# Q and V projections moved from four-term F32R split products to single fp32 matmuls on unsplit activations and weights

A Trainium2 kernel in raw Bass, reviewed for correctness before it was run.

## The reference

~~~python
import numpy as np
import jax
import jax.numpy as jnp
def _softmax(x, axis=-1):
    return jax.nn.softmax(x, axis=axis)
def _gelu(x):
    return jax.nn.gelu(x, approximate=True)
def _silu(x):
    return jax.nn.silu(x)
def _sigmoid(x):
    return jax.nn.sigmoid(x)
def _layernorm(x, axis=-1, eps=1e-05):
    m = jnp.mean(x, axis=axis, keepdims=True)
    v = jnp.var(x, axis=axis, keepdims=True)
    return (x - m) / jnp.sqrt(v + eps)
def _scatter_add(tgt, idx, src, axis=0):
    return tgt.at[idx].add(src)
def _segment_sum(src, seg, n):
    return jax.ops.segment_sum(src, seg, n)
kernel_name = 'mk_seq_preln_d1_jaxref_r4_537309'
def setup_inputs(seed: int=0):
    np.random.seed(seed)
    _w = jnp.asarray
    def _L0_attn_setup():
        import jax, jax.numpy as jnp
        import numpy as np
        B, T, E, H = (2, 512, 256, 16)
        D = E // H
        key = jax.random.key(seed)
        k = jax.random.split(key, 6)
        return {'x': jax.random.normal(k[0], (B, T, E), dtype=jnp.float32), 'w_att_val': jax.random.normal(k[1], (H, D, D), dtype=jnp.float32) * (6.0 / D) ** 0.5, 'wv_w': jax.random.normal(k[2], (E, E), dtype=jnp.float32) * E ** (-0.5), 'wv_b': jnp.zeros((E,), dtype=jnp.float32), 'out_w': jax.random.normal(k[3], (E, E), dtype=jnp.float32) * E ** (-0.5), 'out_b': jnp.zeros((E,), dtype=jnp.float32)}
    _L0_attn_in = _L0_attn_setup()
    def _L0_ffn_setup():
        import jax, jax.numpy as jnp
        import numpy as np
        BLOCK = 16
        _GRID = jnp.array([0.0, 0.5, 1.0, 1.5, 2.0, 3.0, 4.0, 6.0], dtype=jnp.float32)
        _MID = jnp.array([0.25, 0.75, 1.25, 1.75, 2.5, 3.5, 5.0], dtype=jnp.float32)
        def fp4_quant_dequant(x):
            shape = x.shape
            xb = x.reshape(shape[:-1] + (shape[-1] // BLOCK, BLOCK))
            scale = jnp.max(jnp.abs(xb), axis=-1, keepdims=True) / 6.0
            scale = jnp.maximum(scale, jnp.float32(1e-12))
            xn = xb / scale
            idx = jnp.searchsorted(_MID, jnp.abs(xn))
            q = _GRID[idx] * jnp.sign(xn) * scale
            return q.reshape(shape)
        def fp4_linear(x, w):
            xq = fp4_quant_dequant(x)
            wq = fp4_quant_dequant(w)
            return jnp.einsum('bsk,nk->bsn', xq, wq)
        key = jax.random.key(seed)
        k1, k2, k3, k4 = jax.random.split(key, 4)
        H, I = (256, 704)
        x = jax.random.normal(k1, (4, 1024, H), dtype=jnp.float32)
        w_gate = jax.random.normal(k2, (I, H), dtype=jnp.float32) * 0.02
        w_up = jax.random.normal(k3, (I, H), dtype=jnp.float32) * 0.02
        w_down = jax.random.normal(k4, (H, I), dtype=jnp.float32) * 0.02
        return {'x': x, 'w_gate': w_gate, 'w_up': w_up, 'w_down': w_down}
    _L0_ffn_in = _L0_ffn_setup()
    _d = {'L0_attn_x': _L0_attn_in['x'], 'L0_attn_w_att_val': _L0_attn_in['w_att_val'], 'L0_attn_wv_w': _L0_attn_in['wv_w'], 'L0_attn_wv_b': _L0_attn_in['wv_b'], 'L0_attn_out_w': _L0_attn_in['out_w'], 'L0_attn_out_b': _L0_attn_in['out_b'], 'L0_ffn_w_gate': _L0_ffn_in['w_gate'], 'L0_ffn_w_up': _L0_ffn_in['w_up'], 'L0_ffn_w_down': _L0_ffn_in['w_down']}
    _x0 = _d['L0_attn_x']
    _d['L0_attn_x'] = jax.random.normal(jax.random.fold_in(jax.random.key(seed), 1), (16, 512, 256), dtype=_x0.dtype)
    del _x0
    return _d
def reference(L0_attn_x, L0_attn_w_att_val, L0_attn_wv_w, L0_attn_wv_b, L0_attn_out_w, L0_attn_out_b, L0_ffn_w_gate, L0_ffn_w_up, L0_ffn_w_down):
    def _L0_attn_ref(x, w_att_val, wv_w, wv_b, out_w, out_b):
        import jax, jax.numpy as jnp
        import numpy as np
        B, T, E, H = (2, 512, 256, 16)
        D = E // H
        b, t, e = x.shape
        h, d, _ = w_att_val.shape
        x_h = x.reshape(b, t, h, d).transpose(0, 2, 1, 3)
        xw = jnp.einsum('bhtd,hde->bhte', x_h, w_att_val)
        att = jnp.einsum('bhte,bhse->bhts', xw, x_h) / jnp.sqrt(jnp.asarray(d, x.dtype))
        att = jax.nn.softmax(att, axis=-1)
        vx = x @ wv_w.T + wv_b
        vx = vx.reshape(b, t, h, d).transpose(0, 2, 1, 3)
        o = jnp.einsum('bhts,bhsd->bhtd', att, vx)
        o = o.transpose(0, 2, 1, 3).reshape(b, t, e)
        return o @ out_w.T + out_b
    def _L0_ffn_ref(x, w_gate, w_up, w_down):
        import jax, jax.numpy as jnp
        import numpy as np
        BLOCK = 16
        _GRID = jnp.array([0.0, 0.5, 1.0, 1.5, 2.0, 3.0, 4.0, 6.0], dtype=jnp.float32)
        _MID = jnp.array([0.25, 0.75, 1.25, 1.75, 2.5, 3.5, 5.0], dtype=jnp.float32)
        def fp4_quant_dequant(x):
            shape = x.shape
            xb = x.reshape(shape[:-1] + (shape[-1] // BLOCK, BLOCK))
            scale = jnp.max(jnp.abs(xb), axis=-1, keepdims=True) / 6.0
            scale = jnp.maximum(scale, jnp.float32(1e-12))
            xn = xb / scale
            idx = jnp.searchsorted(_MID, jnp.abs(xn))
            q = _GRID[idx] * jnp.sign(xn) * scale
            return q.reshape(shape)
        def fp4_linear(x, w):
            xq = fp4_quant_dequant(x)
            wq = fp4_quant_dequant(w)
            return jnp.einsum('bsk,nk->bsn', xq, wq)
        gate = fp4_linear(x, w_gate)
        y = fp4_linear(x, w_up)
        h = jax.nn.silu(gate) * y
        return fp4_linear(h, w_down)
    x = L0_attn_x
    x = x + _L0_attn_ref(_layernorm(x, axis=-1), L0_attn_w_att_val, L0_attn_wv_w, L0_attn_wv_b, L0_attn_out_w, L0_attn_out_b)
    x = x + _L0_ffn_ref(_layernorm(x, axis=-1), L0_ffn_w_gate, L0_ffn_w_up, L0_ffn_w_down)
    return x
_drawn_inputs = setup_inputs
def setup_inputs(seed=0):
    import zlib
    import numpy as np
    out = dict(_drawn_inputs(seed))
    spreads = {'L0_attn_wv_b': (0.0, 0.1), 'L0_attn_out_b': (0.0, 0.1)}
    factors = {}
    for name, (base, spread) in spreads.items():
        noise = np.random.default_rng([zlib.crc32(name.encode()), seed]).standard_normal(out[name].shape)
        drawn = base * np.exp(spread * noise) if base else spread * noise
        out[name] = jnp.asarray(drawn.astype(out[name].dtype))
    for name, factor in factors.items():
        out[name] = (out[name] * factor).astype(out[name].dtype)
    return out
~~~

## The kernel before

This version passed the check below.

Parts that the change does not touch are left out, as marked.

~~~python
import concourse.bass as bass
from concourse import mybir
from contextlib import ExitStack
F32 = mybir.dt.float32
F32R = mybir.dt.float32r
ALU = mybir.AluOpType
ACT = mybir.ActivationFunctionType
AX = mybir.AxisListType
P = 128
B, T, E = 16, 512, 256
H, D = 16, 16
I = 704
TT = T // P
TILES = B * TT
HALVES = E // P
HH = H // HALVES
QUAD = 4
QUADS = H // QUAD
PAIRS = 2
ROWS = 2
BLK = 16
VW = 32
KM = 4 * D
STORES = (4 + 2) * 16
FK = [(k * P, min(P, I - k * P)) for k in range((I + P - 1) // P)]
CH = I // 2
SHIFT_MIN = 2.0 ** 22 + 2
TIE_DOWN = 1.0 - 2.0 ** -22
SCALE_MIN = 1e-12
EPS = 1e-5
# ... lines 31 to 34 left out
def normalized(dve, xn_row, x_row, mean, rstd):
    return dve.tensor_scalar(xn_row.rearrange("p (a d h) -> p a d h", d=D, h=HH),
                             x_row.rearrange("p o (a h d) -> p (o a) d h", d=D, h=HH),
                             mean, rstd, ALU.subtract, ALU.mult)
def wait(eng, semaphore, count):
    if not (isinstance(count, int) and count <= 0):
        eng.wait_ge(semaphore, count)
# ... lines 42 to 49 left out
def build(nc, x, w_att, wv_w, wv_b, out_w, out_b, w_gate, w_up, w_down, out):
    def dram(name, shape, dt):
        return nc.dram_tensor(name, shape, dt, kind="Internal").ap()
# ... lines 53 to 58 left out
    with whole:
        def sb(name, shape, dt=F32, ctx=whole):
            return ctx.enter_context(nc.sbuf_tensor(name, shape, dt))
# ... lines 62 to 69 left out
        v_dense = sb("v_dense", [P, TT, E])
        stats = sb("stats", [P, TT, 6])
        mean_var = sb("mean_var", [P, TT, 2])
        rstd = sb("rstd", [P, TT])
        sems = {n: whole.enter_context(nc.semaphore(n)) for n in
                ("bn_done", "mv_done", "rstd_base", "rstd_done", "xn_done", "xh_done", "qh_done",
                 "stored0", "stored1")}
        with ExitStack() as prep:
            tiles = dict(
                qw_high=sb("qw_high", [P, HALVES, P], F32R, prep),
                qw_low=sb("qw_low", [P, HALVES, P], F32R, prep),
                vw_high=sb("vw_high", [P, HALVES, E], F32R, prep),
                vw_low=sb("vw_low", [P, HALVES, E], F32R, prep),
                v_bias=sb("v_bias", [P, E], F32, prep),
                xn=xn, splits=splits, v_dense=v_dense, stats=stats, mean_var=mean_var, rstd=rstd,
                minus_half=minus_half, eps=eps, ident=ident, x_all=x_all, out_T=out_T, out_bias=out_bias,
                x_rows=x_rows, q_rows=q_rows, gate_up_kept=gate_up_kept, down_kept=down_kept, sems=sems,
            )
            with ExitStack() as ctx:
                first_block(nc, ctx, x, w_att, wv_w, wv_b, out_w, out_b, w_gate, w_up, w_down, **tiles)
            with ExitStack() as ctx:
                attention_block(nc, ctx, x, max_rows, **tiles)
        with ExitStack() as ctx:
            ffn_block(nc, ctx, x_all, ident, minus_half, eps, *ffn_weights(xn, splits), out)
def ffn_weights(xn, splits):
    flat = splits[:, :, :, :].rearrange("p k a t -> p (k a t)").bitcast(F32)
    n = HALVES * 2 * I
    full = I // P
    down = [flat[:, n + k * E:n + (k + 1) * E] for k in range(full)] + [xn[:, k, :] for k in range(len(FK) - full)]
    return flat[:, 0:n].rearrange("p (a c) -> p a c", a=HALVES), down
def first_block(nc, ctx, x, w_att, wv_w, wv_b, out_w, out_b, w_gate, w_up, w_down,
                xn, splits, v_dense, stats, mean_var, rstd, minus_half, eps, ident, x_all, out_T, out_bias,
                x_rows, q_rows, gate_up_kept, down_kept, sems, qw_high, qw_low, vw_high, vw_low, v_bias):
    def sb(name, shape, dt=F32):
        return ctx.enter_context(nc.sbuf_tensor(name, shape, dt))
    def pb(name, shape):
        return ctx.enter_context(nc.psum_tensor(name, shape, F32))
    def sem(name):
        return ctx.enter_context(nc.semaphore(name))
    NGU = 2 * I // P
    SPLIT, REST = I // P, I % P
    FULL = I // P
# ... lines 112 to 115 left out
    dn_units = sb("dn_units", [P, HALVES, I])
    dn_mag = sb("dn_mag", [P, HALVES, I])
    scale = sb("scale", [P, (NGU * E + HALVES * I) // BLK])
    inverse = sb("inverse", [P, (NGU * E + HALVES * I) // BLK])
    gate_up_T = sb("gate_up_T", [P, HALVES, 2 * I])
    down_T = sb("down_T", [P, len(FK), E])
    vw = sb("vw", [P, HALVES, E])
    ow = sb("ow", [P, HALVES, E])
    vw_dh = sb("vw_dh", [P, HALVES, E])
    vw_T = sb("vw_T", [P, HALVES, E])
    qw = sb("qw", [P, HALVES, P])
    turn_bank = [pb(f"turn_bank{k}", [P, 4, P]) for k in range(2)]
    x_bank = [pb(f"x_half{a}", [P, T]) for a in range(HALVES)]
    q_bank = [pb(f"q_half{a}", [P, T]) for a in range(HALVES)]
    v_bank = [pb(f"v_tiles{a}", [P, 2, E]) for a in range(2)]
    xh, xl, qh, ql = (splits[:, k] for k in range(4))
    bn_done, mv_done, rstd_base, rstd_done, xn_done, xh_done, qh_done = (
        sems[n] for n in ("bn_done", "mv_done", "rstd_base", "rstd_done", "xn_done", "xh_done",
                          "qh_done"))
    stored = [sems[f"stored{a}"] for a in range(HALVES)]
    x_first, gu_loaded, dn_loaded, vw_loaded, ow_loaded, qw_loaded, bias_loaded, kept = (
        sem(n) for n in ("x_first", "gu_loaded", "dn_loaded", "vw_loaded", "ow_loaded", "qw_loaded",
                         "bias_loaded", "kept"))
    ident_zero, ident_made, qw_zero, consts = sem("ident_zero"), sem("ident_made"), sem("qw_zero"), sem("consts")
    vw_ordered, turned, moved = sem("vw_ordered"), sem("turned"), sem("moved")
    qw_high_done, qw_split, vw_high_done, vw_split = (
        sem(n) for n in ("qw_high_done", "qw_split", "vw_high_done", "vw_split"))
    x_turned, xl_done, q_made, ql_done, v_made, v_done = (
        sem(n) for n in ("x0_turned", "x0_low_done", "q0_made", "q0_low_done", "v0_made", "v0_done"))
    dn_quantized = sem("dn_quantized")
    amax_done, scale_done, inverse_done, units_done, mag_done, shifted, unshifted, quantized = (
        sem(n) for n in ("amax_done", "scale_done", "inverse_done", "units_done", "mag_done", "shifted",
                         "unshifted", "quantized"))
    def chunk(tiles, at, width, first):
        flat = [t[:, :, :].rearrange("p r e -> p (r e)")[:, at:at + width] for t in tiles]
        k = slice((first + at) // BLK, (first + at + width) // BLK)
        return (*flat, scale[:, k], inverse[:, k])
    GU_CHUNKS = [(r, min(4, NGU - r)) for r in range(0, NGU, 4)]
    CHUNKS = [chunk((gu, gu_units, gu_mag), r * E, n * E, 0) for r, n in GU_CHUNKS]
    CHUNKS.append(chunk((dn, dn_units, dn_mag), 0, HALVES * I, NGU * E))
    TURNS = [([vw_dh[:, n, a * P:(a + 1) * P] for a in range(HALVES) for n in range(HALVES)],
# ... lines 157 to 159 left out
    GATE_UP_FROM = len(TURNS)
# ... lines 161 to 170 left out
    with nc.Block() as block:
        @block.sync
        def _(sp):
# ... lines 174 to 186 left out
            sp.dma_start(gu[:, SPLIT + 1:NGU, :], w_up[P - REST:I, :].rearrange("(r p) e -> p r e", p=P))\
              .then_inc(gu_loaded, 16)
            sp.dma_start(v_bias[:, :], wv_b.partition_broadcast(P)).then_inc(bias_loaded, 16)
            sp.dma_start(dn[:, :, :], w_down.rearrange("(n p) k -> p n k", p=P)).then_inc(dn_loaded, 16)
            sp.dma_start(ow[:, :, :], out_w.rearrange("(n p) e -> p n e", p=P)).then_inc(ow_loaded, 16)
            sp.dma_start(out_bias[:, :], out_b.partition_broadcast(P)).then_inc(bias_loaded, 16)
            for a in range(HALVES):
                sp.wait_ge(xl_done, a + 1)
                store(a, x_rows, (xh, xl, xl, xh))
            for a in range(HALVES):
                sp.wait_ge(ql_done, a + 1)
                store(a, q_rows, (qh, ql))
            for c, (r, n) in enumerate(GU_CHUNKS):
                sp.wait_ge(moved, GATE_UP_FROM + HALVES * (c + 1))
                cols = slice(r * P, (r + n) * P)
                sp.dma_start(gate_up_kept[:, :, cols], gate_up_T[:, :, cols]).then_inc(kept, 16)
            sp.wait_ge(moved, len(TURNS))
            sp.dma_start(down_kept[:, 0:FULL, :], down_T[:, 0:FULL, :]).then_inc(kept, 16)
            sp.dma_start(down_kept[0:I - FULL * P, FULL, :], down_T[0:I - FULL * P, FULL, :]).then_inc(kept, 16)
            sp.wait_ge(bias_loaded, 32)
            for a in range(HALVES):
                sp.wait_ge(stored[a], STORES)
            sp.wait_ge(kept, 16 * (len(GU_CHUNKS) + 2))
        @block.gpsimd
        def _(pool):
            pool.memset(ident[:, :], 0.0).then_inc(ident_zero, 1)
            pool.memset(qw[:, :, :], 0.0).then_inc(qw_zero, 1)
            pool.wait_ge(ident_zero, 1)
            pool.affine_select(out=ident[:, :], in_=ident[:, :], compare_op=ALU.not_equal, fill=1.0,
# ... lines 216 to 219 left out
            for n in range(HALVES):
                pool.tensor_copy(vw_dh[:, n, :].rearrange("p (a d h) -> p a d h", d=D, h=HH),
                                 vw[:, n, :].rearrange("p (a h d) -> p a d h", d=D, h=HH)).then_inc(vw_ordered, 1)
            pool.wait_ge(consts, 2)
            for d in range(2):
                pool.wait_ge(mv_done, TT * (d + 1))
                wait(pool, xn_done, TT * d)
                pool.tensor_tensor(rstd[:, :], mean_var[:, :, 1], eps[:, :], ALU.add).then_inc(rstd_base, 1)
                pool.wait_ge(rstd_base, d + 1)
# ... lines 229 to 233 left out
        def _(act):
            def move(n):
# ... lines 236 to 241 left out
                elif dst.shape[1] != len(src):
                    bank = bank.rearrange("p (a n) t -> p a (n t)", a=dst.shape[1])
                act.activation(dst, bank, ACT.Copy).then_inc(moved, 1)
            def magnitude(c):
                act.wait_ge(units_done, c + 1)
                act.activation(CHUNKS[c][2], CHUNKS[c][1], ACT.Abs, scale=2.0 ** 22).then_inc(mag_done, 1)
            act.wait_ge(qw_zero, 1)
            for k in range(HH):
                act.dma_start(qw[k:P:HH, :, k * D:(k + 1) * D], w_att[k:H:HH].rearrange("a d e -> d a e"))\
                   .then_inc(qw_loaded, 16)
            move(0)
            for a in range(HALVES):
                act.wait_ge(x_turned, a + 1)
                act.activation(xh[:, a, :], x_bank[a][:, :], ACT.Copy).then_inc(xh_done, 1)
            magnitude(0)
            for a in range(HALVES):
                act.wait_ge(q_made, a + 1)
                act.activation(qh[:, a, :], q_bank[a][:, :], ACT.Copy, scale=D ** -0.5).then_inc(qh_done, 1)
            magnitude(1)
            move(1)
            magnitude(2)
            for n in range(2, 2 + HALVES):
                move(n)
            magnitude(3)
# ... lines 266 to 268 left out
        def _(pe):
            def turn(n):
                src, dst, before = TURNS[n]
                pe.wait_ge(*before)
                if n >= 2:
                    pe.wait_ge(moved, n - 1)
                for k, t in enumerate(src):
                    m = pe.transpose(turn_bank[n % 2][0:dst.shape[0], k, :], t, ident[:, :])
                m.then_inc(turned, 1)
            pe.wait_ge(ident_made, 1)
            turn(0)
            for a in range(HALVES):
                pe.wait_ge(xn_done, TT)
                for s in range(TT):
                    m = pe.transpose(x_bank[a][:, s * P:(s + 1) * P], xn[:, s, a * P:(a + 1) * P], ident[:, :])
                m.then_inc(x_turned, 1)
            pe.wait_ge(qw_split, HALVES)
            for a in range(HALVES):
                pe.wait_ge(xl_done, a + 1)
                terms = [(qw_low, xl), (qw_low, xh), (qw_high, xl), (qw_high, xh)]
                for k, (w, xs) in enumerate(terms):
                    m = pe.matmul(q_bank[a][:, :], w[:, a, :], xs[:, a, :], start=(k == 0),
                                  stop=(k == len(terms) - 1))
                m.then_inc(q_made, 1)
            turn(1)
            pe.wait_ge(vw_split, 1)
            for s in range(TT):
                terms = [(xs, w, n) for xs, w in ((xl, vw_low), (xl, vw_high), (xh, vw_low), (xh, vw_high))
                         for n in range(HALVES)]
                for k, (xs, w, n) in enumerate(terms):
                    m = pe.matmul(v_bank[s // 2][:, s % 2, :], xs[:, n, s * P:(s + 1) * P], w[:, n, :],
                                  start=(k == 0), stop=(k == len(terms) - 1))
                if s % 2 == 1:
                    m.then_inc(v_made, 1)
            for n in range(2, len(TURNS)):
                turn(n)
        @block.vector
        def _(dve):
            def statistics(d):
                wait(dve, mv_done, TT * d)
                for s in range(TT):
                    dve.bn_stats(stats[:, s, :], x_all[:, d * TT + s:d * TT + s + 1, :]).then_inc(bn_done, 1)
            def aggregate(d):
                dve.wait_ge(bn_done, TT * (d + 1))
                wait(dve, xn_done, TT * d)
                for s in range(TT):
                    dve.bn_aggr(mean_var[:, s, :], stats[:, s, :]).then_inc(mv_done, 1)
# ... lines 316 to 322 left out
            def amax(c):
                dve.tensor_reduce(CHUNKS[c][3], blocks(CHUNKS[c][0]), AX.X, ALU.max,
                                  apply_absolute_value=True).then_inc(amax_done, 1)
            def scale_of(c):
                dve.wait_ge(amax_done, c + 1)
# ... lines 328 to 337 left out
            def shift(c, before, after):
                dve.wait_ge(before, c + 1)
                _, units, mag, _, _ = CHUNKS[c]
                dve.scalar_tensor_tensor(out=units, in0=mag, scalar=SHIFT_MIN, in1=units,
                                         op0=ALU.max, op1=ALU.subtract).then_inc(after, 1)
            def low_x(a):
                dve.wait_ge(xh_done, a + 1)
                dve.tensor_tensor(xl[:, a, :], x_bank[a][:, :], xh[:, a, :].bitcast(F32), ALU.subtract)\
                   .then_inc(xl_done, 1)
            def low_q(a):
                dve.wait_ge(qh_done, a + 1)
                dve.scalar_tensor_tensor(out=ql[:, a, :], in0=q_bank[a][:, :], scalar=D ** -0.5,
                                         in1=qh[:, a, :].bitcast(F32), op0=ALU.mult, op1=ALU.subtract)\
                   .then_inc(ql_done, 1)
            dve.wait_ge(x_first, 16)
            statistics(0)
            aggregate(0)
            normalize(0)
            statistics(1)
            dve.wait_ge(qw_loaded, 16 * HH)
            turned_cols = [qw[:, a, :].rearrange("p (h e) -> p e h", e=D) for a in range(HALVES)]
            cols = [[t[:, a, :].rearrange("p (e h) -> p e h", h=HH) for t in (qw_high, qw_low)]
                    for a in range(HALVES)]
            for a in range(HALVES):
                dve.tensor_copy(cols[a][0], turned_cols[a]).then_inc(qw_high_done, 1)
            aggregate(1)
            for a in range(HALVES):
                dve.wait_ge(qw_high_done, a + 1)
                dve.tensor_tensor(cols[a][1], turned_cols[a], cols[a][0].bitcast(F32),
                                  ALU.subtract).then_inc(qw_split, 1)
            dve.wait_ge(gu_loaded, 64)
            amax(0)
            dve.wait_ge(moved, 1)
            dve.tensor_copy(vw_high[:, :, :], vw_T[:, :, :]).then_inc(vw_high_done, 1)
            low_x(0)
            dve.wait_ge(vw_high_done, 1)
            dve.tensor_tensor(vw_low[:, :, :], vw_T[:, :, :], vw_high[:, :, :].bitcast(F32),
                              ALU.subtract).then_inc(vw_split, 1)
            low_x(1)
            scale_of(0)
            amax(1)
            invert(0)
            scale_of(1)
            in_units(0)
            invert(1)
            low_q(0)
            low_q(1)
# ... lines 385 to 391 left out
            for a in range(2):
                dve.wait_ge(v_made, a + 1)
                dve.tensor_tensor(v_dense[:, 2 * a:2 * a + 2, :], v_bank[a][:, :, :],
                                  v_bias[:, :].unsqueeze(1).broadcast_to([P, 2, E]), ALU.add).then_inc(v_done, 1)
            invert(2)
            shift(0, shifted, unshifted)
# ... lines 398 to 404 left out
            in_units(3)
            shift(2, shifted, unshifted)
            shift(3, mag_done, shifted)
            shift(3, shifted, unshifted)
            dve.wait_ge(unshifted, len(CHUNKS))
            src, units, _, sc, _ = CHUNKS[-1]
            dve.tensor_tensor(blocks(src), blocks(units), spread(sc, BLK), ALU.mult).then_inc(dn_quantized, 1)
def attention_block(nc, ctx, x, max_rows, xn, splits, v_dense, stats, mean_var, rstd, minus_half, eps, ident,
                    x_all, out_T, out_bias, x_rows, q_rows, gate_up_kept, down_kept, sems,
                    qw_high, qw_low, vw_high, vw_low, v_bias):
    def sb(name, shape, dt=F32):
        return ctx.enter_context(nc.sbuf_tensor(name, shape, dt))
    def pb(name, shape):
        return ctx.enter_context(nc.psum_tensor(name, shape, F32))
    def sem(name):
        return ctx.enter_context(nc.semaphore(name))
    q_stack = [sb(f"q_stack{g}", [P, PAIRS, T], F32R) for g in range(QUADS)]
    x_stack = [sb(f"x_stack{g}", [P, PAIRS, T], F32R) for g in range(QUADS)]
    max_stack = [sb(f"max_stack{u}", [P, PAIRS, T], F32R) for u in range(2)]
    max_ones = sb("max_ones", [P, 1, P], F32R)
    x_mid = sb("x_mid", [P, E])
    one = sb("one", [P, 1])
    raw = [sb(f"raw_{n}", [P, T]) for n in "xq"]
    xh, xl, qh, ql = (splits[:, k] for k in range(4))
    v = [sb(f"v_quad{g}", [P, TT, QUAD, VW]) for g in range(QUADS)]
    probs = [sb(f"probs{j}", [P, QUAD, T]) for j in range(TT)]
    pv_rows = [sb(f"pv_rows{u}", [P, T]) for u in range(2)]
    pv_more = sb("pv_more", [P, T])
    o_rows = sb("o_rows", [P, TT, E])
    o_T = [sb(f"o_T{a}", [P, T]) for a in range(HALVES)]
    neg_max = [sb(f"neg_max{u}", [P, QUAD * TT]) for u in range(2)]
    max_cols = [sb(f"max_cols{u}", [P, 2 * QUAD * TT]) for u in range(2)]
# ... lines 437 to 447 left out
    STACK = ROWS * 3 * 16
# ... lines 449 to 457 left out
    LAST = B * QUADS - 1
    IN_STEP = {(0, 1): ("x0", "rows3"), (0, 3): ("q0", "x1", "turn0"), (1, 1): ("rows0",), (1, 3): ("v0", "turn1"),
               (2, 1): ("q1", "rows1"), (2, 3): ("proj0",), (3, 1): ("v1",), (3, 3): ("rows2", "proj1")}
    ALL = [kind for kinds in IN_STEP.values() for kind in kinds]
    PREPARE = ("x0", "q0", "x1", "q1", "v0", "v1")
    FINISH = ("rows3", "turn0", "turn1", "proj0", "proj1")
    BY_ACT = [kind for kind in ALL if kind[0] in "xq" or kind[:4] == "turn"]
    BY_DVE = [kind for kind in ALL if kind not in BY_ACT]
    TILES_IN_RING = []
# ... lines 467 to 474 left out
    AT = {tile: n for n, tile in enumerate(TILES_IN_RING) if tile}
    def bank(tile):
        return ring[AT[tile] % len(ring)]
    def stands(kind, b):
# ... lines 479 to 482 left out
        return {0: kind not in FINISH, B - 1: kind not in PREPARE,
                B: kind in FINISH}.get(b, True)
    def use(kind, b, kinds=ALL):
        order = [k for k in kinds if stands(k, b)]
        if isinstance(b, int):
# ... lines 488 to 532 left out
    STATS = [(1, 0), (1, 1), (1, 2), (2, 0)]
    AGGREGATE = (2, 1)
    POOL_STEP = {(0, 0): ("maxima", "values0", "halves", "x0"), (0, 1): ("values1",), (0, 3): ("values2",),
# ... lines 536 to 538 left out
    ZEROED = 2
    POOL_SET = ZEROED + 2 + ROWS + 2 * QUADS
# ... lines 541 to 544 left out
    with nc.Block() as block:
        @block.gpsimd
        def _(pool):
            def fill(n, at, value):
                wait(pool, pool_set, n)
                pool.memset(at, value).then_inc(pool_set, 1)
                return n + 1
# ... lines 552 to 564 left out
            def deviation(d):
                pool.wait_ge(mv_done, TT * (d + 1))
                wait(pool, xn_done, TT * d)
                pool.tensor_tensor(rstd[:, :], mean_var[:, :, 1], eps[:, :], ALU.add).then_inc(rstd_base, 1)
                pool.wait_ge(rstd_base, d + 1)
                pool.tensor_tensor(rstd[:, :], rstd[:, :], minus_half[:, :], ALU.pow).then_inc(rstd_done, 1)
            def split_maxima(i, g, start):
# ... lines 572 to 578 left out
                pool.tensor_tensor(max_cols[u][:, n:2 * n].bitcast(F32R), neg_max[u][:, :],
                                   max_cols[u][:, 0:n], ALU.subtract).then_inc(m_low, 1)
            def ready_values(b, g, first):
                i = QUADS * b + g
# ... lines 583 to 590 left out
                                 .rearrange("p s (h d) -> p s h d", d=D)).then_inc(v_spread, 1)
            def add_halves(i, g):
                pool.wait_ge(pv_begun, i + 1)
                pool.wait_ge(pv_ended, i + 1)
                pool.tensor_tensor(pv_rows[g % 2][:, :], pv_more[:, :], pv_rows[g % 2][:, :], ALU.add)\
                    .then_inc(pv_summed, 1)
            def split(kind, b):
                a = int(kind[1])
                at, high, low, high_done, low_done = (
                    (raw[0], xh, xl, xh_done, x_low) if kind[0] == "x" else
                    (raw[1], qh, ql, qh_done, q_low))
                pool.wait_ge(kept_used, use(kind, b, BY_ACT) + 1)
                pool.wait_ge(stored[a], STORES * (b + 1))
                pool.tensor_tensor(high[:, a, :], at[:, :], one[:, :].broadcast_to([P, T]), ALU.mult).then_inc(high_done, 1)
                pool.wait_ge(high_done, HALVES * (b + 1) + a + 1)
                pool.tensor_tensor(low[:, a, :], at[:, :], high[:, a, :].bitcast(F32), ALU.subtract)\
                    .then_inc(low_done, 1)
            def normalize(d, s):
                if s == 0:
                    pool.wait_ge(rstd_done, d + 1)
                    pool.wait_ge(misc_ready, use("x1", d - 2) + 1)
                else:
                    pool.wait_ge(xn_done, TT * d + s)
                pool.tensor_tensor(x_mid[:, :], x_all[:, bass.ds(d * TT + s, 1), :].rearrange("p o e -> p (o e)"),
                                   mean_var[:, s, 0:1].broadcast_to([P, E]), ALU.subtract).then_inc(x_centred, 1)
                pool.wait_ge(x_centred, TT * (d - 2) + s + 1)
                pool.tensor_tensor(xn[:, s, :].rearrange("p (a d h) -> p a d h", d=D, h=HH),
# ... lines 618 to 651 left out
        def _(sp):
# ... lines 653 to 664 left out
            def store(c, a, dst, name, rows):
                sp.wait_ge(x_low if name[0] == "x" else q_low, HALVES * (c - 1) + a + 1)
                for k, t in enumerate(rows):
                    sp.dma_start(dst[bass.ds(c, 1), a, k].rearrange("o d h t -> (o d h) t"),
# ... lines 669 to 686 left out
            batch(B - 2)
            sp.wait_ge(sum_used, use("v1", B - 2, BY_DVE) + 1)
            gate_up_T, down_T = ffn_weights(xn, splits)
            sp.dma_start(gate_up_T, gate_up_kept).then_inc(ffn_loaded, 16)
            for k, (_, width) in enumerate(FK):
                sp.dma_start(down_T[k][0:width, :], down_kept[0:width, k, :]).then_inc(ffn_loaded, 16)
            batch(B - 1)
            sp.wait_ge(ffn_loaded, 16 * (1 + len(FK)))
        @block.tensor
        def _(pe):
            def max_scores(b, g, n):
# ... lines 698 to 704 left out
                for m in range(ROWS):
                    pe.matmul(bank(tiles[m])[:, :], row_tile(q_stack[q], m)[:, p, s * P:(s + 1) * P],
                              row_tile(x_stack[q], m)[:, p, :], start=True, stop=True).then_inc(m_ready, 1)
            def key_scores(i, g, j, p, start):
                if not (start and j == 0):
# ... lines 710 to 713 left out
                for m in range(ROWS):
                    pe.matmul(scores[ROWS * p + m][:, :], row_tile(max_ones, m)[:, 0, :],
                              row_tile(max_stack[g % 2], m)[:, p, :], start=False, stop=True).then_inc(s_ready, 1)
            def weigh_values(b, g, second):
                i, q = (QUADS * b + g - 1, (g - 1) % QUADS) if second else (QUADS * b + g, g)
# ... lines 719 to 729 left out
                                      start=(j == steps[0]), stop=(j == steps[1]))
                m.then_inc(pv_done, 1)
            def prepare(kind, c):
                a, out = int(kind[1]), bank(kind)
                if kind[0] == "x":
                    pe.wait_ge(xn_done, TT * (c + 1))
                    for s in range(TT):
                        m = pe.transpose(out[:, s * P:(s + 1) * P], xn[:, s, a * P:(a + 1) * P], ident[:, :])
                elif kind[0] == "q":
                    pe.wait_ge(x_low, HALVES * (c - 1) + a + 1)
                    terms = [(qw_low, xl), (qw_low, xh), (qw_high, xl), (qw_high, xh)]
                    for k, (w, xs) in enumerate(terms):
                        m = pe.matmul(out[:, :], w[:, a, :], xs[:, a, :], start=(k == 0),
                                      stop=(k == len(terms) - 1))
                else:
                    pe.wait_ge(x_low, HALVES * c)
                    for half in range(2):
                        s = 2 * a + half
                        terms = [(xs, w, n) for xs, w in ((xl, vw_low), (xl, vw_high), (xh, vw_low), (xh, vw_high))
                                 for n in range(HALVES)]
                        for k, (xs, w, n) in enumerate(terms):
                            m = pe.matmul(out[:, half * E:(half + 1) * E], xs[:, n, s * P:(s + 1) * P], w[:, n, :],
                                          start=(k == 0), stop=(k == len(terms) - 1))
                m.then_inc(misc_ready, 1)
            def finish(kind, b):
                out, a = bank(kind), int(kind[4])
                if kind[:4] == "rows":
                    pe.wait_ge(pv_summed, QUADS * (b - (a == 3)) + a + 1)
                    for s in range(TT):
                        m = pe.transpose(out[:, s * P:(s + 1) * P], pv_rows[a % 2][:, s * P:(s + 1) * P],
                                         ident[:, :])
                elif kind[:4] == "turn":
                    if a == 0:
                        pe.wait_ge(sum_used, uses_before(b, BY_DVE))
                    else:
                        pe.wait_ge(sum_used, use("rows3", b, BY_DVE) + 1)
                    for s in range(TT):
                        m = pe.transpose(out[:, s * P:(s + 1) * P], o_rows[:, s, a * P:(a + 1) * P],
                                         ident[:, :])
                else:
                    pe.wait_ge(kept_used, use("turn1", b, BY_ACT) + 1)
                    for half in range(2):
                        t = 2 * a + half
# ... lines 773 to 819 left out
        def _(act):
# ... lines 821 to 826 left out
            def end_half(i, g):
                act.wait_ge(pv_done, 2 * i + 2)
                wait(act, pv_summed, i)
                act.activation(pv_more[:, :], bank(("pv", (g + 1) % QUADS, 0))[:, :], ACT.Copy).then_inc(pv_ended, 1)
            def begin_half(i, g):
                act.wait_ge(pv_done, 2 * i + 1)
                act.activation(pv_rows[g % 2][:, :], bank(("pv", g, 1))[:, :], ACT.Copy).then_inc(pv_begun, 1)
            def turn(kind, b):
                act.wait_ge(misc_ready, use(kind, b) + 1)
                act.activation(o_T[int(kind[4])][:, :], bank(kind)[:, :], ACT.Copy).then_inc(kept_used, 1)
            def keep(kind, c):
                a = int(kind[1])
                act.wait_ge(misc_ready, use(kind, c - 1) + 1)
                if kind[0] == "x":
                    wait(act, x_low, HALVES * (c - 1) + a)
                    act.activation(raw[0][:, :], bank(kind)[:, :], ACT.Copy).then_inc(kept_used, 1)
                else:
                    wait(act, q_low, HALVES * (c - 1) + a)
                    act.activation(raw[1][:, :], bank(kind)[:, :], ACT.Copy, scale=D ** -0.5).then_inc(kept_used, 1)
            def quad(b, g, first, last):
                i = QUADS * b + g
                for j in range(TT):
                    exponentials(i, j, first and g == 0)
                    if j == 0 and not (first and g == 0):
                        end_half(i - 1, (g - 1) % QUADS)
                    if j == 2:
                        begin_half(i, g)
                    for kind in IN_STEP.get((g, j), ()):
# ... lines 855 to 893 left out
        def _(dve):
            def reduce_max(i, g, k):
# ... lines 896 to 900 left out
                dve.tensor_reduce(neg_max[g % 2][:, at:at + 1], tile[:, :],
                                  AX.X, ALU.max, negate=True).then_inc(m_used, 1)
            def turn_maxima(i, g, start):
                dve.wait_ge(m_low, i + 1)
# ... lines 905 to 907 left out
            def statistics(d, tiles):
                wait(dve, mv_done, TT * d)
                dve.wait_ge(x_loaded, 16 * (d - 1))
                for s in tiles:
                    dve.bn_stats(stats[:, s, :], x_all[:, bass.ds(d * TT + s, 1), :]).then_inc(bn_done, 1)
            def aggregate_waits(d):
                dve.wait_ge(bn_done, TT * (d + 1))
                wait(dve, xn_done, TT * d)
            def aggregate():
                for s in range(TT):
                    dve.bn_aggr(mean_var[:, s, :], stats[:, s, :]).then_inc(mv_done, 1)
            def keep_values(kind, c):
                a = int(kind[1])
                dve.wait_ge(misc_ready, use(kind, c - 1) + 1)
                wait(dve, v_spread, QUADS * c)
                dve.tensor_tensor(v_dense[:, 2 * a:2 * a + 2, :], bank(kind)[:, :].rearrange("p (s e) -> p s e", e=E),
                                  v_bias[:, :].unsqueeze(1).broadcast_to([P, 2, E]), ALU.add)\
                   .then_inc(sum_used, 1)
            def weigh_rows(kind, b):
                g = int(kind[4])
                rows = bank(kind)[:, :].rearrange("p (s h c) -> p s h c", h=QUAD, c=VW)
                dve.wait_ge(misc_ready, use(kind, b) + 1)
                dve.reciprocal(recip[:, :, :], rows[:, :, :, D]).then_inc(recip_done, 1)
                dve.wait_ge(recip_done, QUADS * (b - (g == 3)) + g + 1)
# ... lines 932 to 935 left out
            def add_residual(kind, b):
                dve.wait_ge(misc_ready, use(kind, b) + 1)
                dve.wait_ge(bias_added, TT * b)
                at = x_all[:, bass.ds(TT * (b - 1) + 2 * int(kind[4]), 2), :]
# ... lines 940 to 983 left out
def ffn_block(nc, ctx, x_all, ident, minus_half, eps, gate_up_T, down_T, out):
    def sb(name, shape, dt=F32):
        return ctx.enter_context(nc.sbuf_tensor(name, shape, dt))
    def pb(name, shape):
        return ctx.enter_context(nc.psum_tensor(name, shape, F32))
    def sem(name):
        return ctx.enter_context(nc.semaphore(name))
# ... lines 991 to 1011 left out
    MOVES = 3
    S = 6
    ROUNDS = (-4, (1, TILES // 4 - 1), TILES + 2, 4)
    def exists(n):
        return not isinstance(n, int) or 0 <= n < TILES
    with nc.Block() as block:
        @block.gpsimd
        def _(pool):
            def deviation(n, u):
                pool.wait_ge(f_mv, n + 1)
                wait(pool, f_xn, n - 1)
                pool.tensor_tensor(rstd[u][:, :], mean_var[u][:, 1:2], eps[:, 0:1], ALU.add)\
                    .then_inc(f_base, 1)
                pool.wait_ge(f_base, n + 1)
                pool.tensor_tensor(rstd[u][:, :], rstd[u][:, :], minus_half[:, 0:1], ALU.pow)\
                    .then_inc(f_rstd, 1)
            def scale_back(n, level, scale, out, step, freed, freed_by, done):
                pool.wait_ge(step, S * (n + 1))
                wait(pool, freed, freed_by)
                pool.tensor_tensor(blocks(out), blocks(level), spread(scale, BLK), ALU.mult).then_inc(done, 1)
            def body(n, u):
                if exists(n + 4):
# ... lines 1034 to 1042 left out
        def _(dve):
            def amax(n, src, scale, step, freed):
                wait(dve, freed, n - 1)
                dve.tensor_reduce(scale, blocks(src), AX.X, ALU.max, apply_absolute_value=True)\
                   .then_inc(step, 1)
            def scale_of(n, scale, step):
                dve.wait_ge(step, S * n + 1)
                dve.tensor_scalar(scale, scale, 1.0 / 6.0, SCALE_MIN, ALU.mult, ALU.max).then_inc(step, 1)
# ... lines 1051 to 1207 left out
_INS = ['L0_attn_x', 'L0_attn_w_att_val', 'L0_attn_wv_w', 'L0_attn_wv_b', 'L0_attn_out_w', 'L0_attn_out_b',
        'L0_ffn_w_gate', 'L0_ffn_w_up', 'L0_ffn_w_down']
_OUTS = [((16, 512, 256), 'float32')]
def kernel(**inputs):
# ... lines 1212 to 1217 left out
    for name in _INS:
        a = _np.ascontiguousarray(inputs[name])
        arrays[f"in_{name}_dram"] = a
        args.append(nc.dram_tensor(f"in_{name}_dram", a.shape, _mybir.dt.from_np(a.dtype), kind="ExternalInput").ap())
    for i, (shape, dtype) in enumerate(_OUTS):
        dt = _mybir.dt.from_np(_np.dtype(dtype))
        args.append(nc.dram_tensor(f"out_{i}_dram", shape, dt, kind="ExternalOutput").ap())
# ... lines 1225 to 1229 left out
~~~

## The change

The query and value projections no longer sum four high/low F32R products. They run plain fp32 matmuls on an unsplit copy of the transposed normalized activations, against the fp32 weights `qw_cols` and `vw_T`. ScalarE makes that copy, as `raw` in the first block and as one `raw_x` buffer per half in the attention block, so TensorE no longer waits for the low parts. The high/low split stays only for the rows stored for the score stacks, and the weight splits with their semaphores go away.

~~~diff
--- before.py
+++ after.py
@@ -75,12 +75,10 @@
                 ("bn_done", "mv_done", "rstd_base", "rstd_done", "xn_done", "xh_done", "qh_done",
                  "stored0", "stored1")}
         with ExitStack() as prep:
             tiles = dict(
-                qw_high=sb("qw_high", [P, HALVES, P], F32R, prep),
-                qw_low=sb("qw_low", [P, HALVES, P], F32R, prep),
-                vw_high=sb("vw_high", [P, HALVES, E], F32R, prep),
-                vw_low=sb("vw_low", [P, HALVES, E], F32R, prep),
+                qw_cols=sb("qw_cols", [P, HALVES, P], F32, prep),
+                vw_T=sb("vw_T", [P, HALVES, E], F32, prep),
                 v_bias=sb("v_bias", [P, E], F32, prep),
                 xn=xn, splits=splits, v_dense=v_dense, stats=stats, mean_var=mean_var, rstd=rstd,
                 minus_half=minus_half, eps=eps, ident=ident, x_all=x_all, out_T=out_T, out_bias=out_bias,
                 x_rows=x_rows, q_rows=q_rows, gate_up_kept=gate_up_kept, down_kept=down_kept, sems=sems,
@@ -98,9 +96,9 @@
     down = [flat[:, n + k * E:n + (k + 1) * E] for k in range(full)] + [xn[:, k, :] for k in range(len(FK) - full)]
     return flat[:, 0:n].rearrange("p (a c) -> p a c", a=HALVES), down
 def first_block(nc, ctx, x, w_att, wv_w, wv_b, out_w, out_b, w_gate, w_up, w_down,
                 xn, splits, v_dense, stats, mean_var, rstd, minus_half, eps, ident, x_all, out_T, out_bias,
-                x_rows, q_rows, gate_up_kept, down_kept, sems, qw_high, qw_low, vw_high, vw_low, v_bias):
+                x_rows, q_rows, gate_up_kept, down_kept, sems, qw_cols, vw_T, v_bias):
     def sb(name, shape, dt=F32):
         return ctx.enter_context(nc.sbuf_tensor(name, shape, dt))
     def pb(name, shape):
         return ctx.enter_context(nc.psum_tensor(name, shape, F32))
@@ -121,9 +119,9 @@
     down_T = sb("down_T", [P, len(FK), E])
     vw = sb("vw", [P, HALVES, E])
     ow = sb("ow", [P, HALVES, E])
     vw_dh = sb("vw_dh", [P, HALVES, E])
-    vw_T = sb("vw_T", [P, HALVES, E])
+    raw = sb("raw_first", [P, HALVES, T])
     qw = sb("qw", [P, HALVES, P])
     turn_bank = [pb(f"turn_bank{k}", [P, 4, P]) for k in range(2)]
     x_bank = [pb(f"x_half{a}", [P, T]) for a in range(HALVES)]
     q_bank = [pb(f"q_half{a}", [P, T]) for a in range(HALVES)]
@@ -137,10 +135,9 @@
         sem(n) for n in ("x_first", "gu_loaded", "dn_loaded", "vw_loaded", "ow_loaded", "qw_loaded",
                          "bias_loaded", "kept"))
     ident_zero, ident_made, qw_zero, consts = sem("ident_zero"), sem("ident_made"), sem("qw_zero"), sem("consts")
     vw_ordered, turned, moved = sem("vw_ordered"), sem("turned"), sem("moved")
-    qw_high_done, qw_split, vw_high_done, vw_split = (
-        sem(n) for n in ("qw_high_done", "qw_split", "vw_high_done", "vw_split"))
+    qw_ordered, x_copied = sem("qw_ordered"), sem("x_copied")
     x_turned, xl_done, q_made, ql_done, v_made, v_done = (
         sem(n) for n in ("x0_turned", "x0_low_done", "q0_made", "q0_low_done", "v0_made", "v0_done"))
     dn_quantized = sem("dn_quantized")
     amax_done, scale_done, inverse_done, units_done, mag_done, shifted, unshifted, quantized = (
@@ -252,8 +249,9 @@
             move(0)
             for a in range(HALVES):
                 act.wait_ge(x_turned, a + 1)
                 act.activation(xh[:, a, :], x_bank[a][:, :], ACT.Copy).then_inc(xh_done, 1)
+                act.activation(raw[:, a, :], x_bank[a][:, :], ACT.Copy).then_inc(x_copied, 1)
             magnitude(0)
             for a in range(HALVES):
                 act.wait_ge(q_made, a + 1)
                 act.activation(qh[:, a, :], q_bank[a][:, :], ACT.Copy, scale=D ** -0.5).then_inc(qh_done, 1)
@@ -281,24 +279,18 @@
                 pe.wait_ge(xn_done, TT)
                 for s in range(TT):
                     m = pe.transpose(x_bank[a][:, s * P:(s + 1) * P], xn[:, s, a * P:(a + 1) * P], ident[:, :])
                 m.then_inc(x_turned, 1)
-            pe.wait_ge(qw_split, HALVES)
+            pe.wait_ge(qw_ordered, HALVES)
             for a in range(HALVES):
-                pe.wait_ge(xl_done, a + 1)
-                terms = [(qw_low, xl), (qw_low, xh), (qw_high, xl), (qw_high, xh)]
-                for k, (w, xs) in enumerate(terms):
-                    m = pe.matmul(q_bank[a][:, :], w[:, a, :], xs[:, a, :], start=(k == 0),
-                                  stop=(k == len(terms) - 1))
-                m.then_inc(q_made, 1)
+                pe.wait_ge(x_copied, a + 1)
+                pe.matmul(q_bank[a][:, :], qw_cols[:, a, :], raw[:, a, :], start=True, stop=True).then_inc(q_made, 1)
             turn(1)
-            pe.wait_ge(vw_split, 1)
+            pe.wait_ge(moved, 1)
             for s in range(TT):
-                terms = [(xs, w, n) for xs, w in ((xl, vw_low), (xl, vw_high), (xh, vw_low), (xh, vw_high))
-                         for n in range(HALVES)]
-                for k, (xs, w, n) in enumerate(terms):
-                    m = pe.matmul(v_bank[s // 2][:, s % 2, :], xs[:, n, s * P:(s + 1) * P], w[:, n, :],
-                                  start=(k == 0), stop=(k == len(terms) - 1))
+                for n in range(HALVES):
+                    m = pe.matmul(v_bank[s // 2][:, s % 2, :], raw[:, n, s * P:(s + 1) * P], vw_T[:, n, :],
+                                  start=(n == 0), stop=(n == HALVES - 1))
                 if s % 2 == 1:
                     m.then_inc(v_made, 1)
             for n in range(2, len(TURNS)):
                 turn(n)
@@ -354,26 +346,15 @@
             aggregate(0)
             normalize(0)
             statistics(1)
             dve.wait_ge(qw_loaded, 16 * HH)
-            turned_cols = [qw[:, a, :].rearrange("p (h e) -> p e h", e=D) for a in range(HALVES)]
-            cols = [[t[:, a, :].rearrange("p (e h) -> p e h", h=HH) for t in (qw_high, qw_low)]
-                    for a in range(HALVES)]
             for a in range(HALVES):
-                dve.tensor_copy(cols[a][0], turned_cols[a]).then_inc(qw_high_done, 1)
+                dve.tensor_copy(qw_cols[:, a, :].rearrange("p (e h) -> p e h", h=HH),
+                                qw[:, a, :].rearrange("p (h e) -> p e h", e=D)).then_inc(qw_ordered, 1)
             aggregate(1)
-            for a in range(HALVES):
-                dve.wait_ge(qw_high_done, a + 1)
-                dve.tensor_tensor(cols[a][1], turned_cols[a], cols[a][0].bitcast(F32),
-                                  ALU.subtract).then_inc(qw_split, 1)
             dve.wait_ge(gu_loaded, 64)
             amax(0)
-            dve.wait_ge(moved, 1)
-            dve.tensor_copy(vw_high[:, :, :], vw_T[:, :, :]).then_inc(vw_high_done, 1)
             low_x(0)
-            dve.wait_ge(vw_high_done, 1)
-            dve.tensor_tensor(vw_low[:, :, :], vw_T[:, :, :], vw_high[:, :, :].bitcast(F32),
-                              ALU.subtract).then_inc(vw_split, 1)
             low_x(1)
             scale_of(0)
             amax(1)
             invert(0)
@@ -410,9 +391,9 @@
             src, units, _, sc, _ = CHUNKS[-1]
             dve.tensor_tensor(blocks(src), blocks(units), spread(sc, BLK), ALU.mult).then_inc(dn_quantized, 1)
 def attention_block(nc, ctx, x, max_rows, xn, splits, v_dense, stats, mean_var, rstd, minus_half, eps, ident,
                     x_all, out_T, out_bias, x_rows, q_rows, gate_up_kept, down_kept, sems,
-                    qw_high, qw_low, vw_high, vw_low, v_bias):
+                    qw_cols, vw_T, v_bias):
     def sb(name, shape, dt=F32):
         return ctx.enter_context(nc.sbuf_tensor(name, shape, dt))
     def pb(name, shape):
         return ctx.enter_context(nc.psum_tensor(name, shape, F32))
@@ -423,9 +404,9 @@
     max_stack = [sb(f"max_stack{u}", [P, PAIRS, T], F32R) for u in range(2)]
     max_ones = sb("max_ones", [P, 1, P], F32R)
     x_mid = sb("x_mid", [P, E])
     one = sb("one", [P, 1])
-    raw = [sb(f"raw_{n}", [P, T]) for n in "xq"]
+    raw_x, raw_q = [sb(f"raw_x{a}", [P, T]) for a in range(HALVES)], sb("raw_q", [P, T])
     xh, xl, qh, ql = (splits[:, k] for k in range(4))
     v = [sb(f"v_quad{g}", [P, TT, QUAD, VW]) for g in range(QUADS)]
     probs = [sb(f"probs{j}", [P, QUAD, T]) for j in range(TT)]
     pv_rows = [sb(f"pv_rows{u}", [P, T]) for u in range(2)]
@@ -596,10 +577,10 @@
                     .then_inc(pv_summed, 1)
             def split(kind, b):
                 a = int(kind[1])
                 at, high, low, high_done, low_done = (
-                    (raw[0], xh, xl, xh_done, x_low) if kind[0] == "x" else
-                    (raw[1], qh, ql, qh_done, q_low))
+                    (raw_x[a], xh, xl, xh_done, x_low) if kind[0] == "x" else
+                    (raw_q, qh, ql, qh_done, q_low))
                 pool.wait_ge(kept_used, use(kind, b, BY_ACT) + 1)
                 pool.wait_ge(stored[a], STORES * (b + 1))
                 pool.tensor_tensor(high[:, a, :], at[:, :], one[:, :].broadcast_to([P, T]), ALU.mult).then_inc(high_done, 1)
                 pool.wait_ge(high_done, HALVES * (b + 1) + a + 1)
@@ -735,22 +716,17 @@
                     pe.wait_ge(xn_done, TT * (c + 1))
                     for s in range(TT):
                         m = pe.transpose(out[:, s * P:(s + 1) * P], xn[:, s, a * P:(a + 1) * P], ident[:, :])
                 elif kind[0] == "q":
-                    pe.wait_ge(x_low, HALVES * (c - 1) + a + 1)
-                    terms = [(qw_low, xl), (qw_low, xh), (qw_high, xl), (qw_high, xh)]
-                    for k, (w, xs) in enumerate(terms):
-                        m = pe.matmul(out[:, :], w[:, a, :], xs[:, a, :], start=(k == 0),
-                                      stop=(k == len(terms) - 1))
+                    pe.wait_ge(kept_used, use(f"x{a}", c - 1, BY_ACT) + 1)
+                    m = pe.matmul(out[:, :], qw_cols[:, a, :], raw_x[a][:, :], start=True, stop=True)
                 else:
-                    pe.wait_ge(x_low, HALVES * c)
+                    pe.wait_ge(kept_used, use("x1", c - 1, BY_ACT) + 1)
                     for half in range(2):
                         s = 2 * a + half
-                        terms = [(xs, w, n) for xs, w in ((xl, vw_low), (xl, vw_high), (xh, vw_low), (xh, vw_high))
-                                 for n in range(HALVES)]
-                        for k, (xs, w, n) in enumerate(terms):
-                            m = pe.matmul(out[:, half * E:(half + 1) * E], xs[:, n, s * P:(s + 1) * P], w[:, n, :],
-                                          start=(k == 0), stop=(k == len(terms) - 1))
+                        for n in range(HALVES):
+                            m = pe.matmul(out[:, half * E:(half + 1) * E], raw_x[n][:, s * P:(s + 1) * P],
+                                          vw_T[:, n, :], start=(n == 0), stop=(n == HALVES - 1))
                 m.then_inc(misc_ready, 1)
             def finish(kind, b):
                 out, a = bank(kind), int(kind[4])
                 if kind[:4] == "rows":
@@ -837,13 +813,13 @@
             def keep(kind, c):
                 a = int(kind[1])
                 act.wait_ge(misc_ready, use(kind, c - 1) + 1)
                 if kind[0] == "x":
-                    wait(act, x_low, HALVES * (c - 1) + a)
-                    act.activation(raw[0][:, :], bank(kind)[:, :], ACT.Copy).then_inc(kept_used, 1)
+                    wait(act, x_low, HALVES * (c - 2) + a + 1)
+                    act.activation(raw_x[a][:, :], bank(kind)[:, :], ACT.Copy).then_inc(kept_used, 1)
                 else:
                     wait(act, q_low, HALVES * (c - 1) + a)
-                    act.activation(raw[1][:, :], bank(kind)[:, :], ACT.Copy, scale=D ** -0.5).then_inc(kept_used, 1)
+                    act.activation(raw_q[:, :], bank(kind)[:, :], ACT.Copy, scale=D ** -0.5).then_inc(kept_used, 1)
             def quad(b, g, first, last):
                 i = QUADS * b + g
                 for j in range(TT):
                     exponentials(i, j, first and g == 0)
~~~

## The check

The check is the build for the chip, then a run in the instruction-level simulator with its race detector on. The run must end, and the outputs must be finite and agree with the reference within bounds. The ways it can end:

A. it passes
B. a data race: two accesses to the same memory (SBUF, PSUM or DRAM) that nothing orders, a PSUM bank conflict among them
C. a semaphore race: a wait that different increments can meet, or an increment or clear that is not ordered with a wait and can change what the wait sees
D. deadlock or hang: instructions wait on each other for ever, whether the build finds the cycle, the simulator stops, or the run times out
E. NaN or inf turns up in an output or on the way
F. wrong values: finite, but they differ from the reference by more than the check allows
G. a read of memory that was never written or still holds another tile's data, or an access out of bounds
H. the build refuses the kernel: no space, an operand or instruction that the hardware rules do not allow, or a check of the builder such as low-precision accumulation
I. the chip stops the program with an error

## The review, before the run

**Attention block, `raw_x`.**
- ScalarE writes `raw_x[a]` in `keep`. Pool's `split` reads it, and so do the PE matmuls q_a, v0 and v1.
- Write to read is ordered. PE waits `kept_used` at `use(f"x{a}", c - 1, BY_ACT) + 1` for q, and at the `x1` count for v. ScalarE runs x0 before x1, so v sees both halves.
- Rewrite against Pool: batch c, half a brings `x_low` to 2(c-1)+a+1. The previous batch's value is 2(c-2)+a+1, which is exactly the new wait. At c=1 it is a-1 ≤ 0 and is rightly skipped.
- Rewrite against PE: `keep` waits for `misc_ready` from the new x_a transpose. That count includes the previous batch's v1, so its reads are finished.

**Splits and the FFN weight load.**
- PE no longer reads `splits`, so v1 no longer waits on `x_low` directly.
- SP's own stores wait on `x_low` and `q_low` before the load that overwrites `splits`. Completion of those stores never came through v1's wait on `x_low`, so that is unchanged.
- Readers of `xn` are still covered by `sum_used` for v1.

**Deadlock.** In the attention block the new waits were already implied by the old ones, or are weaker. In the first block, PE waits for `x_copied`, `qw_ordered` and `moved >= 1`, and none of these depends on later PE work.

**First block, SBUF.**
- `qw_cols` is written after `qw_loaded`, and PE waits `qw_ordered` 2.
- `vw_T` is written by `move(0)`, and PE waits `moved` 1.
- PE has seen `x_copied` 2 before the V matmuls.
- `vw_T` and `qw_cols` are in the `prep` scope, so they survive into the attention block.

**Space.** `prep` shrinks from 7 KiB to 4 KiB per partition. The first block adds 4 KiB and drops 2 KiB, and the attention block adds 2 KiB. Each phase ends 1 KiB smaller. PSUM in the first block stays at eight banks.

**Shapes and numerics.** Outputs are 512 or 256 fp32 columns, within one bank. Both operands are F32. V accumulates over two halves with correct start and stop. Full fp32 products are no less accurate than the split sum.

**First block, PSUM: the place that deserves the least trust.** ScalarE now reads each `x_bank[a]` twice:

`act.activation(xh[:, a, :], x_bank[a][:, :], ACT.Copy).then_inc(xh_done, 1)`
`act.activation(raw[:, a, :], x_bank[a][:, :], ACT.Copy).then_inc(x_copied, 1)`

VectorE's `low_x(a)` waits only `dve.wait_ge(xh_done, a + 1)` and then reads the same `x_bank[a]`. `xh_done` fires after the first copy, so it releases VectorE just as ScalarE starts the second. Only PE waits on `x_copied`.

For a=0, `xh_done` = 1 says nothing about the raw copy of half 0. For a=1, `xh_done` = 2 proves the raw copy of half 0 but not that of half 1. The other DVE wait here, `gu_loaded`, comes from DMA. The deleted `moved` wait would not have helped, because `move(0)` precedes both copies.

Each `x_bank[a]` is 512 fp32, one whole bank, and both engines read all 128 partitions. The Trainium skill's page "PSUM — Partial Sum Buffer" says two engines on one bank and quadrant collide even when both only read, and that the readers can get wrong data. The old code had one ScalarE read per bank, finished before VectorE started. The similar `q_bank` pair is still ordered that way through `qh_done`.

`amax(0)` and the weight loads may keep the two reads apart in time, but no semaphore does. The remaining doubt is whether the detector counts a read against a read as a bank conflict. Having `low_x` wait `x_copied` at a+1 would close it.

**Not visible.** The ring-bank release waits and SP's `batch` are left out. A release that leaned on the old `x_low` wait in `prepare` would also surface as a race.

Chances: A 33%, B 57%, C 1%, D 2%, E 1%, F 2%, G 1%, H 2%, I 1%.

Forecast: B

## The result

The version failed with a data race.

~~~text
PsumBankConflict: PSUM bank conflict (core 0): DVE READ(x_half0) and the earlier Activation READ(x_half0) both use PSUM bank 2, partitions 0-31, and nothing orders them: the earlier instruction is Activation instruction #11 and engine DVE is only synchronized with Activation instructions through #10. Two engines may not access one 2048-byte PSUM bank within the same 32-partition quadrant at the same time, reads included and whether or not their bytes overlap (here partitions 0-127 on Activation and 0-127 on DVE): the bank is one single-ported RAM per partition and the hardware does not arbitrate. On trn2 the NEFF runs to completion and NRT reports TRAINIUM_NC_ERROR_TYPE_PSUM_COLLISION (NRT_EXEC_COMPLETED_WITH_ERR, code 1004), a colliding read can return corrupted data and a colliding Activation or DVE write is mostly dropped; measured for every pairing of a PE write, an Activation read or write and a DVE read or write in one block, clean across quadrants and across banks. Order the two with a semaphore wait, or put them on different banks. (neuron-cc's scheduler fences such pairs, in a pass concourse does not run; Tile serializes the accesses to each PSUM bank.)
Prior Instruction I-135 : ACT Activation out=[dt.float32@raw_first_set:[[1024, 128], [1, 512]]] in=[dt.float32@x_half0_set:[[512, 128], [1, 512]], 0, 1, 0] func=ActivationFunctionType.Copy  update:S[x_copied]++1
Current Instruction I-298 : DVE TensorTensor wait:S[xh_done]>=1 out=[dt.float32r@splits_set+1024:[[4096, 128], [1, 512]]] in=[dt.float32@x_half0_set:[[512, 128], [1, 512]], dt.float32@splits_set:[[4096, 128], [1, 512]]] op=AluOpType.subtract  update:S[x0_low_done]++1
~~~

## The repair

A later version passed the same check. Against the failing version:

~~~diff
--- before.py
+++ after.py
@@ -243,20 +243,20 @@
                 act.wait_ge(units_done, c + 1)
                 act.activation(CHUNKS[c][2], CHUNKS[c][1], ACT.Abs, scale=2.0 ** 22).then_inc(mag_done, 1)
             act.wait_ge(qw_zero, 1)
             for k in range(HH):
                 act.dma_start(qw[k:P:HH, :, k * D:(k + 1) * D], w_att[k:H:HH].rearrange("a d e -> d a e"))\
                    .then_inc(qw_loaded, 16)
             move(0)
             for a in range(HALVES):
                 act.wait_ge(x_turned, a + 1)
+                act.activation(raw[:, a, :], x_bank[a][:, :], ACT.Copy).then_inc(x_copied, 1)
                 act.activation(xh[:, a, :], x_bank[a][:, :], ACT.Copy).then_inc(xh_done, 1)
-                act.activation(raw[:, a, :], x_bank[a][:, :], ACT.Copy).then_inc(x_copied, 1)
             magnitude(0)
             for a in range(HALVES):
                 act.wait_ge(q_made, a + 1)
                 act.activation(qh[:, a, :], q_bank[a][:, :], ACT.Copy, scale=D ** -0.5).then_inc(qh_done, 1)
             magnitude(1)
             move(1)
             magnitude(2)
             for n in range(2, 2 + HALVES):
                 move(n)
@@ -328,19 +328,20 @@
                                          in1=spread(CHUNKS[c][4], BLK), op0=ALU.mult, op1=ALU.mult)\
                    .then_inc(units_done, 1)
             def shift(c, before, after):
                 dve.wait_ge(before, c + 1)
                 _, units, mag, _, _ = CHUNKS[c]
                 dve.scalar_tensor_tensor(out=units, in0=mag, scalar=SHIFT_MIN, in1=units,
                                          op0=ALU.max, op1=ALU.subtract).then_inc(after, 1)
             def low_x(a):
                 dve.wait_ge(xh_done, a + 1)
-                dve.tensor_tensor(xl[:, a, :], x_bank[a][:, :], xh[:, a, :].bitcast(F32), ALU.subtract)\
+                dve.wait_ge(x_copied, a + 1)
+                dve.tensor_tensor(xl[:, a, :], raw[:, a, :], xh[:, a, :].bitcast(F32), ALU.subtract)\
                    .then_inc(xl_done, 1)
             def low_q(a):
                 dve.wait_ge(qh_done, a + 1)
                 dve.scalar_tensor_tensor(out=ql[:, a, :], in0=q_bank[a][:, :], scalar=D ** -0.5,
                                          in1=qh[:, a, :].bitcast(F32), op0=ALU.mult, op1=ALU.subtract)\
                    .then_inc(ql_done, 1)
             dve.wait_ge(x_first, 16)
             statistics(0)
             aggregate(0)
~~~

## Which parts matter

Each of these was run through the same check:

- only the part of the repair at lines 252 to 253 (from `act.activation(xh[:, a, :], x_bank[a][:, :], ACT.Copy).then_inc(xh_don`) of the failing version: passed the check
- only the part of the repair at lines 337 to 337 (from `dve.tensor_tensor(xl[:, a, :], x_bank[a][:, :], xh[:, a, :].bitcast(F3`) of the failing version: passed the check

## Why

The fault is a PSUM bank conflict between two reads in the first block. The change gave ScalarE a second read of each `x_bank[a]`, placed after the increment that releases VectorE:

`act.activation(xh[:, a, :], x_bank[a][:, :], ACT.Copy).then_inc(xh_done, 1)`
`act.activation(raw[:, a, :], x_bank[a][:, :], ACT.Copy).then_inc(x_copied, 1)`

VectorE's `low_x(a)` still waited only with `dve.wait_ge(xh_done, a + 1)`, and then read the same `x_bank[a]` in its subtraction. Before the change that wait was enough, because the `xh` copy was ScalarE's only read of the bank.

The order of events for a=0, the trip in the message, is as follows. ScalarE finishes the `xh` copy and `xh_done` becomes 1. VectorE may now start, since its instruction carries `wait:S[xh_done]>=1`. ScalarE goes on to the raw copy, whose increment goes to `x_copied`, and VectorE never waits on that semaphore.

This matches the message: VectorE "is only synchronized with Activation instructions through #10", and the raw copy is #11. The bank number fits too. The two `turn_bank` tensors are declared first and fill one bank each, so `x_half0` lies in bank 2. Both reads cover partitions 0-127, so every quadrant is shared.

By the code, the a=1 trip has the same gap. `xh_done` = 2 proves the raw copy of half 0, but not that of half 1. The message names only the a=0 pair.

The repair has two parts, and each passed alone.

- **The part at lines 252 to 253** swaps the two ScalarE copies. `xh_done` is then raised by the later of the two reads. VectorE's unchanged wait covers both, because ScalarE runs its instructions in order. This is a real ordering.
- **The part at line 337** adds `dve.wait_ge(x_copied, a + 1)` and makes the subtraction read `raw[:, a, :]` in place of `x_bank[a]`. VectorE no longer touches the bank, and the wait orders its read of `raw` after the copy that fills it. `raw` is a plain fp32 copy of the bank, so the subtraction gets the same input.

Either part cures the conflict; neither merely silences the check. Together they are redundant. With the swap in place, the added wait is already implied by `xh_done`.

Within the second part, the wait alone with VectorE still reading `x_bank[a]` should also be enough, since it orders the raw copy before the subtraction (not run). Reading `raw` without the wait and without the swap would leave the read of `raw` in SBUF unordered with its write (not run).

The rest of the change is not at fault: the single fp32 matmuls, the `raw_x` buffers and the relaxed waits in the attention block are all in the repaired version, which passed.

The message reports missing order. It does not show whether the two reads overlapped in time. VectorE has `gu_loaded` and `amax(0)` to get through before `low_x(0)`, and nothing shown gives their timing.

## On a chip

The fault could do harm on a chip if the two reads overlap in time. The Trainium skill's page "PSUM — Partial Sum Buffer" reports measured collisions for a ScalarE read against a VectorE read in one bank and quadrant: the run ends with status 1004 and the readers mostly get wrong data. Whether this kernel's timing would bring the reads together is not shown.

## The review in hindsight

The review was right. The deciding step was to list every reader of `x_bank[a]` after the change and ask which semaphore each increment feeds: "`xh_done` fires after the first copy, so it releases VectorE just as ScalarE starts the second." It also worked out half 1 separately and saw that the deleted `moved` wait gave no cover.

Its remaining doubt, whether the detector counts a read against a read, is settled by the message, which says "reads included". The page the review had just cited says the same of the hardware, so the 33% for a pass was generous.

The remedy it proposed, a wait on `x_copied` at `a + 1`, is one of the two lines of the second repair part. It was not run by itself. Its worry about the left-out ring-bank waits is answered by the repaired version passing with the attention block unchanged.

## What to carry to other kernels

When a change adds a second access to a PSUM bank on one engine, find every other engine that is released by the first access's semaphore. Its wait may no longer cover the last use. Treat two reads as a conflict: on one bank and quadrant, ScalarE and VectorE must be ordered even when both only read. Two repairs each passed here on its own: letting the last access raise the semaphore that the other engine waits on, and having that engine read an SBUF copy behind the copy's own semaphore. In another kernel, check every remaining access to the bank, and to the copy, as well.
